# A change to a kernel

A Trainium2 kernel in raw Bass. Each change is traced through the code before it is run; then its result is given, and at the end why.

## The inputs

The reference program's inputs, by name, type and shape:

~~~text
L0_attn_x: float32 [4, 1024, 128]
L0_attn_ln_gamma: float32 [128]
L0_attn_ln_beta: float32 [128]
L0_attn_w_qkv: float32 [128, 384]
L0_attn_b_qkv: float32 [384]
L0_attn_w_out: float32 [128, 128]
L0_attn_b_out: float32 [128]
L0_ffn_Wg_s: float32 [256, 128]
L0_ffn_Wu_s: float32 [256, 128]
L0_ffn_Wd_s: float32 [128, 256]
L0_ffn_Wg: float32 [8, 256, 128]
L0_ffn_Wu: float32 [8, 256, 128]
L0_ffn_Wd: float32 [8, 128, 256]
L0_ffn_Wr: float32 [8, 128]
L0_ffn_rb: float32 [8]
L1_attn_Wq: float32 [2048, 128]
L1_attn_Wk: float32 [2048, 128]
L1_attn_Wv: float32 [2048, 128]
L1_attn_Wo: float32 [128, 2048]
L1_attn_lambda_q1: float32 [8, 128]
L1_attn_lambda_k1: float32 [8, 128]
L1_attn_lambda_q2: float32 [8, 128]
L1_attn_lambda_k2: float32 [8, 128]
L1_attn_rms_scale: float32 [256]
L1_ffn_w_gate: float32 [352, 128]
L1_ffn_w_up: float32 [352, 128]
L1_ffn_w_down: float32 [128, 352]
~~~

## The kernel

This version passes the check below. Parts that the changes do not touch are left out, as marked.

~~~python
import math
from contextlib import ExitStack
import concourse.bass as bass
from concourse import mybir
ALU = mybir.AluOpType
ACT = mybir.ActivationFunctionType
AX = mybir.AxisListType.X
F32 = mybir.dt.float32
F32R = mybir.dt.float32r
I32 = mybir.dt.int32
B, T, C = 4, 1024, 128
NT = T // 128
A_EARLY = 124384
SB_END = 229344
class Sem:
    def __init__(self, handle):
        self.handle, self.n = handle, 0
    def now(self):
        return (self, self.n)
# ... lines 20 to 23 left out
class Lane:
    def __init__(self):
        self.items, self.seen = [], {}
    def put(self, fn, waits=None, inc=None, by=1):
        for sem, value in flat(waits):
            if self.seen.get(sem, 0) < value:
                self.seen[sem] = value
                self.items.append((None, sem, value))
        self.items.append((fn, inc, by))
        if inc is not None:
            inc.n += by
            return inc.now()
        return None
# ... lines 37 to 71 left out
def layer0_attention(pg, io, g, following=()):
    nc, pe, act, dve, pool, sp = pg.nc, pg.pe, pg.act, pg.dve, pg.pool, pg.sp
    P, xres, ident, xn = g.P, g.xres, g.ident, g.xn
    SCALE = float(8.0 ** -0.5)
    NU = 4 * B
# ... lines 77 to 86 left out
    Kp, Qs = [None] * 3, [None] * 3
    for i in (1, 2):
        Kp[i] = sb(f"a_Kp{i}", [128, 4, T], F32R)
# ... lines 90 to 94 left out
    hn = sb("a_hn", [128, NT, 128])
# ... lines 96 to 100 left out
    Kp[0] = sb("a_Kp0", [128, 4, T], F32R)
    Qs[0] = sb("a_Qs0", [128, T], F32R)
    PT = [[sb(f"a_PT{j}_{i}", [128, 512]) for i in range(4)] for j in range(4)]
    Vp = [sb(f"a_Vp{i}", [128, NT * 144 + 32]) for i in range(2)]
    tq = [sb(f"a_tq{i}", [128, 512]) for i in range(2)]
    th = [sb(f"a_th{i}", [128, 512]) for i in range(2)]
# ... lines 107 to 122 left out
    s_wh = pg.sem("a_wh")
    s_ws = pg.sem("a_ws")
    s_z = pg.sem("a_z")
    s_hT = pg.sem("a_hT_pe")
    s_hTa = pg.sem("a_hT_act")
    s_hh = pg.sem("a_hh")
    s_v = pg.sem("a_v_pe")
    s_vd = pg.sem("a_v_dve")
    s_qk = pg.sem("a_qk_pe")
    s_tq = pg.sem("a_tq")
    s_th = pg.sem("a_th")
    s_qs = pg.sem("a_qs")
    s_kd = [pg.sem(f"a_kdma{i}") for i in range(3)]
    s_mm = pg.sem("a_max_pe")
    s_mx = pg.sem("a_max_dve")
    s_nm = pg.sem("a_nm")
    s_mt = pg.sem("a_mt_pe")
    s_ma = pg.sem("a_mt_act")
    s_ml = pg.sem("a_mt_dve")
    s_md = [[pg.sem(f"a_mdma{i}_{c}") for c in range(2)] for i in range(3)]
    s_st = pg.sem("a_st")
    s_ex = pg.sem("a_exp")
    s_pv = pg.sem("a_pv")
    s_oe = pg.sem("a_oe")
    s_ot = pg.sem("a_ot_pe")
    s_rc = pg.sem("a_rc")
    s_on = pg.sem("a_on")
    s_oc = pg.sem("a_oc_pe")
    s_oca = pg.sem("a_oc_act")
    s_op = pg.sem("a_op_pe")
    s_ad = pg.sem("a_add")
    s_xn = pg.sem("a_xn")
    for dst, src in ((wqk[:, :, :, :], io["wqk"]), (wv[:, :], io["wv"]), (wo[:, :], io["wo0"]),
                     (bqk[:, :, :], io["bqk"]), (msk[:, :], io["msk"]), (gb[:, :], io["gb"]),
                     (bvo[:, :, :], io["bvo"].broadcast_to([128, 2, 128]))):
        t_w = sp.put(lambda e, dst=dst, src=src: e.dma_start(dst, src), inc=s_w, by=16)
    for b in range(1, B):
        g.t_x[b] = g.load_x(b, b)
    t_kz, t_vz = {}, {}
# ... lines 162 to 168 stand in the diff
    t_hT, t_hh, t_V, t_xadd = {}, {}, {}, {}
    t_n2, t_hn, t_tr = {}, {}, {}
    xb = lambda b: xres[:, 8 * b:8 * b + 8, :]
    def residual(b, t):
        t_n2[b] = t
        def add():
            t1 = pool.put(lambda e: e.tensor_tensor(xb(b), xb(b), xn[:, :, :], ALU.add), [t], inc=s_xn)
            t_xadd[b] = pool.put(lambda e: e.tensor_tensor(
                xb(b), xb(b), bvo[:, 1, :].unsqueeze(1).to_broadcast([128, 8, 128]), ALU.add), [t1, t_w], inc=s_xn)
        pg.later(8, add)
    def norms(b):
        return (g.ln(xb(b), xn, lambda: g.t_x[b], lambda: [t_hn.get(b - 1), t_xadd.get(b - 1)],
                     lambda t: residual(b, t)) +
                g.ln(xn, hn, lambda: t_n2[b], lambda: t_tr.get(b - 1), lambda t: t_hn.update({b: t})))
    nb = sb("a_nb", [128, NT])
    s_f = [pg.sem("a_first_" + n) for n in ("dve", "pool", "act")]
    def first_norms():
        done = {}
        def stats(src, h, ready):
            for t in range(4 * h, 4 * h + 4):
                tk = dve.put(lambda e, t=t: e.bn_stats(g.st[:, t, :], src[:, t, :]), ready, inc=s_f[0])
            for t in range(4 * h, 4 * h + 4):
                ta = dve.put(lambda e, t=t: e.bn_aggr(g.mv[:, t, :], g.st[:, t, :]), [tk, *ready], inc=s_f[0])
            c = slice(4 * h, 4 * h + 4)
            tv = dve.put(lambda e: e.tensor_scalar(g.ve[:, c], g.mv[:, c, 1], 1e-5, None, ALU.add), [ta], inc=s_f[0])
            return pool.put(lambda e: e.tensor_tensor(g.rs[:, c], g.ve[:, c], g.mh[:, c], ALU.pow), [tv, g.t_mh],
                            inc=s_f[1])
        def apply(src, dst, h, rs):
            c = slice(4 * h, 4 * h + 4)
            tb = dve.put(lambda e: e.scalar_tensor_tensor(out=nb[:, c], in0=g.mv[:, c, 0], scalar=-1.0,
                                                          in1=g.rs[:, c], op0=ALU.mult, op1=ALU.mult), [rs],
                         inc=s_f[0])
            for t in range(4 * h, 4 * h + 4):
                if t % 2:
                    ta = act.put(lambda e, t=t: e.activation(dst[:, t, :], src[:, t, :], ACT.Identity,
                                                             bias=nb[:, t:t + 1], scale=g.rs[:, t:t + 1]), [tb],
                                 inc=s_f[2])
                else:
                    td = dve.put(lambda e, t=t: e.tensor_scalar(dst[:, t, :], src[:, t, :], g.mv[:, t, 0:1],
                                                                g.rs[:, t:t + 1], ALU.subtract, ALU.mult), [rs],
                                 inc=s_f[0])
# ... lines 210 to 226 stand in the diff
        for i in range(4):
            tt = pe.put(lambda e, i=i: e.transpose(ps[:, 128 * i:128 * i + 128], hn[:, 4 * c + i, :], ident),
                        [fr, t_hn[b]], inc=s_hT if i == 3 else None)
        t_tr[b] = tt
        cs = slice(512 * c, 512 * c + 512)
        for dst in (hTh[b % 2], hT):
            ta = act.put(lambda e, dst=dst: e.activation(dst[:, cs], ps, ACT.Identity, bias=gb[:, 1:2],
                                                         scale=gb[:, 0:1]),
                         [tt, t_w, t_V.get(b - 1), hfree.get(b - 2), t_hh.get((b - 1, c))], inc=s_hTa)
        ring.free[k] = t_hT[b] = ta
        t_hh[b, c] = on.put(lambda e: e.tensor_tensor(hTl[b % 2][:, cs], hT[:, cs], hTh[b % 2][:, cs].bitcast(F32),
                                                      ALU.subtract), [ta, hfree.get(b - 2)],
                            inc=s_hh if on is pool else s_f[0])
    def values(b, r):
        k, ps, fr = ring.take()
        for i in range(4):
            tt = pe.put(lambda e, i=i: e.matmul(ps[:, 128 * i:128 * i + 128],
                                                hT[:, (4 * r + i) * 128:(4 * r + i + 1) * 128], wv[:, :],
                                                start=True, stop=True),
                        [fr, t_hT[b], t_w], inc=s_v if i == 3 else None)
        dst = Vp[b % 2][:, 0:NT * 144].rearrange("p (t h d) -> p t h d", t=NT, d=9)[:, 4 * r:4 * r + 4, :, 0:8]
        src = ps.rearrange("p (t h d) -> p t h d", t=4, d=8)
        bv = bvo[:, 0, :].rearrange("p (h d) -> p h d", d=8)
        for i in range(4):
            td = dve.put(lambda e, i=i: e.tensor_tensor(dst[:, i], src[:, i], bv, ALU.add),
                         [tt, t_vz[b % 2], t_pv.get(4 * b - 5)], inc=s_vd)
        ring.free[k] = td
        t_V[b] = td
    t_Q, t_K, t_K0 = {}, {0: None}, {}
    t_pv, t_st, t_m = {}, {}, {}
    tqr = Ring([0, 1])
    def project(u, w, c, on=pool):
        b, gr = divmod(u, 4)
        s_t, s_q = (s_th, s_qs) if on is pool else (s_f[0], s_f[0])
        k, ps, fr = ring.take()
        cs = slice(512 * c, 512 * c + 512)
        passes = ((wqkh, hTh), (wqkh, hTl), (wqkl, hTh))
        for i, (a, h) in enumerate(passes):
            tt = pe.put(lambda e, i=i, a=a, h=h: e.matmul(ps, a[:, w, gr, :], h[b % 2][:, cs],
                                                          start=(i == 0), stop=(i == 2)),
                        [fr, *t_ws, t_hh[b, c]], inc=s_qk if i == 2 else None)
        hfree[b] = tt
        q, _, _ = tqr.take()
        ta = act.put(lambda e: e.activation(tq[q][:, :], ps, ACT.Identity, bias=bqk[:, w, gr:gr + 1]),
                     [tt, tqr.free[q]], inc=s_tq)
        ring.free[k] = ta
        before = t_st.get(u - 3) if w == 0 else s_kd[(u - 2) % 3].now() if u >= 2 else None
        dst = Qs[u % 3] if w == 0 else Kc[u % 2]
        tp = on.put(lambda e: e.tensor_scalar(th[q][:, :].bitcast(F32R), tq[q][:, :], 1.0, 0.0,
                                              ALU.mult, ALU.add), [ta], inc=s_t)
        tp = on.put(lambda e: e.tensor_scalar(th[q][:, :], th[q][:, :], msk[:, w:w + 1], 0.0,
                                              ALU.mult, ALU.add), [tp], inc=s_t)
        if u == 0 and w:
            both = []
# ... lines 281 to 287 stand in the diff
        tqr.free[q] = tp = on.put(lambda e: e.tensor_tensor(dst[:, cs], th[q][:, :], tq[q][:, :], ALU.add),
                                  [tp, before], inc=s_q)
        if w == 0:
            t_Q[u, c] = tp
        elif c == 1:
            for j in range(4):
                sp.put(lambda e, j=j: e.dma_start(Kp[u % 3][32 * j:32 * j + 32, j, :].bitcast(F32),
                                                  Kc[u % 2][32 * j:32 * j + 32, :].bitcast(F32)),
                       [tp, t_kz[u % 3], t_st.get(u - 3)], inc=s_kd[u % 3], by=16)
            t_K[u] = s_kd[u % 3].now()
    def maxima(u, t, j, half):
        k, ps, fr = ring.take()
        fr = [fr, t_K0[j, half]] if u == 0 else fr
        tt = pe.put(lambda e: e.matmul(ps, Qs[u % 3][:, 128 * t:128 * t + 128],
                                       Kp[u % 3][:, j, 512 * half:512 * half + 512], start=True, stop=True),
                    [fr, t_Q[u, t // 4], t_K[u]], inc=s_mm)
        ring.free[k] = dve.put(lambda e: e.tensor_reduce(mx2[u % 2][:, 16 * (t // 4) + 4 * j + t % 4, half:half + 1], ps,
                                                         AX, ALU.max),
                               [tt, t_m.get((u - 2, t // 4, "nm"))], inc=s_mx)
    def maxima_row1(u, c):
        t_m[u, c, "nm"] = dve.put(lambda e: e.tensor_reduce(nm[u % 2][c][:, :], mx2[u % 2][:, 16 * c:16 * c + 16, :],
                                                            AX, ALU.max, negate=True),
                                  [s_mx.now(), t_m.get((u - 2, c, "pe"))], inc=s_nm)
    def maxima_row2(u, c):
        k, ps, fr = ring.take()
        t_m[u, c, "pe"] = pe.put(lambda e: e.transpose(ps[0:16, 0:128], nm[u % 2][c][:, :], ident),
                                 [fr, t_m[u, c, "nm"]], inc=s_mt)
        m = mT[u % 2][c]
        ta = act.put(lambda e: e.activation(m[:, 0, :], ps[0:16, 0:128], ACT.Copy),
                     [t_m[u, c, "pe"], t_m.get((u - 2, c))], inc=s_ma)
        ring.free[k] = t2 = act.put(lambda e: e.activation(m[:, 1, :].bitcast(F32), ps[0:16, 0:128], ACT.Copy),
                                    inc=s_ma)
        def low():
            td = dve.put(lambda e: e.tensor_tensor(m[:, 1, :], m[:, 1, :].bitcast(F32), m[:, 0, :].bitcast(F32),
                                                   ALU.subtract), [t2], inc=s_ml)
            for j in range(4):
                for r in range(2):
                    t_m[u, c] = sp.put(lambda e, j=j, r=r: e.dma_start(
                        Qs[u % 3][32 * j + 24 + r:32 * j + 25 + r, 512 * c:512 * c + 512].bitcast(F32).rearrange(
                            "p (t q) -> p t q", t=4),
                        m[4 * j:4 * j + 4, r, :].bitcast(F32)),
                        [td, s_mm.now()], inc=s_md[u % 3][c], by=16)
# ... lines 330 to 332 left out
    def scores(u, hs, j):
        c, kt = divmod(hs, 8)
        k, ps, fr = st_ring.take()
        t_st[u] = tt = pe.put(lambda e: e.matmul(ps, Kp[u % 3][:, j, 128 * kt:128 * kt + 128],
# ... lines 337 to 341 left out
    def sums(u, hs):
        b, gr = divmod(u, 4)
        c, kt = divmod(hs, 8)
        for j in range(4):
            at = 144 * kt + 9 * (4 * gr + j)
            tt = pe.put(lambda e, j=j, at=at: e.matmul(O[32 * j:32 * j + 32, :], Vp[b % 2][:, at:at + 32],
# ... lines 348 to 356 left out
    def divide(u, r):
# ... lines 358 to 360 left out
        for i in range(4):
            tt = pe.put(lambda e, i=i: e.transpose(ps[:, 128 * i:128 * i + 128],
                                                   OT[:, (4 * r + i) * 128:(4 * r + i + 1) * 128], ident),
                        [fr, t_oe[u, r]], inc=s_ot if i == 3 else None)
        t_ot[u, r] = tt
        v = ps.rearrange("p (t j d) -> p t j d", t=4, j=4)
        t1 = dve.put(lambda e: e.reciprocal(rc[r][:, :, :], v[:, :, :, 8]), [tt], inc=s_rc)
        dst = Oa[:, 4 * r:4 * r + 4, 32 * gr:32 * gr + 32].rearrange("p t (j d) -> p t j d", j=4)
        td = dve.put(lambda e: e.tensor_tensor(dst, v[:, :, :, 0:8],
                                               rc[r][:, :, :].unsqueeze(3).to_broadcast([128, 4, 4, 8]), ALU.mult),
                     [t1, t_oc.get((b - 1, r))], inc=s_on)
        ring.free[k] = td
        t_on[u, r] = td
    t_oca, t_op = {}, {}
    def turn_o(b, r):
        k, ps, fr = ring.take()
        for i in range(4):
            tt = pe.put(lambda e, i=i: e.transpose(ps[:, 128 * i:128 * i + 128], Oa[:, 4 * r + i, :], ident),
                        [fr, t_on[4 * b + 3, r]], inc=s_oc if i == 3 else None)
        t_oc[b, r] = tt
        t_oca[b, r] = ring.free[k] = act.put(lambda e: e.activation(Oc[:, 512 * r:512 * r + 512], ps, ACT.Copy),
                                             [tt, t_op.get((b - 1, r))], inc=s_oca)
    def out_project(b, r):
        k, ps, fr = ring.take()
        for i in range(4):
            tt = pe.put(lambda e, i=i: e.matmul(ps[:, 128 * i:128 * i + 128],
                                                Oc[:, (4 * r + i) * 128:(4 * r + i + 1) * 128], wo[:, :],
                                                start=True, stop=True),
                        [fr, t_oca[b, r], t_w], inc=s_op if i == 3 else None)
        t_op[b, r] = tt
        xs = xres[:, 8 * b + 4 * r:8 * b + 4 * r + 4, :].rearrange("p t c -> p (t c)")
        g.t_x1[b, r] = ring.free[k] = dve.put(lambda e: e.tensor_tensor(xs, ps, xs, ALU.add),
                                              [tt, t_xadd[b]], inc=s_ad)
    DELTA = 2
    LAG = 4 + DELTA
    hooks = {}
    def hook(s, slot, fn, *a):
        hooks.setdefault((s + slot // 8, slot % 8), []).append((fn, a))
    t0 = first_norms()
# ... lines 400 to 407 stand in the diff
    for u in range(NU):
        b, gr = divmod(u, 4)
        s0 = 8 * u
        if gr == 1 and b + 1 < B:
            for i, f in enumerate(norms(b + 1)):
                hook(s0, 5 * i + 4 * (i // 10), f)
            for c in range(2):
                hook(s0 + 15 + c, 3, turn_h, b + 1, c)
                hook(s0 + 19 + c, 3, values, b + 1, c)
        if u + 1 < NU:
            for i, (w, c) in enumerate(((1, 0), (1, 1), (0, 0), (0, 1))):
                hook(s0 + 2 + i, 1, project, u + 1, w, c)
        for c in range(2):
            hook(s0 + 3 + 4 * c, 7, maxima_row1, u, c)
            hook(s0 + 4 + 4 * c, 2, maxima_row2, u, c)
        e0 = s0 + LAG
        for r in range(2):
            hook(e0 + 5 + 4 * r, 1, divide, u, r)
            if gr == 3:
                hook(e0 + 6 + 4 * r, 1, turn_o, b, r)
                hook(e0 + 7 + 4 * r, 1, out_project, b, r)
    g.a_early_free = lambda: [t_st[13], t_st[14], hfree[3], t_V[3], t_xadd[3], t_tr[3], s_kd[1].now(),
                              s_kd[0].now(), s_kd[2].now()]
    nxt = iter(following)
    for s in range(8 * NU + LAG + 2):
        for i in range(8):
# ... lines 434 to 440 stand in the diff
            if i % 4 == 1 and 0 <= up < NU:
                sums(up, m_p // 4)
            for fn, a in hooks.get((s, i), ()):
                fn(*a)
            if ue == NU - 1:
                for fn in next(nxt, ()):
                    fn()
            pg.tick()
    g.kp0_free = lambda: t_st[NU - 1]
    g.a_free = lambda: [t_oe[NU - 1, 0], t_oe[NU - 1, 1], t_st[NU - 1], s_ad.now(), s_rc.now()]
    g.bank_free = {0: st_ring.free[0], 1: st_ring.free[1], 2: st_ring.free[2], 4: t_oe[NU - 1, 1]}
    return [fn_a for k in sorted(hooks) if k[0] > s for fn_a in hooks[k]]
NE, NI = 9, 256
class Moe:
    LAG = 3
    def __init__(self, pg, io, g):
        self.pg, self.io, self.g = pg, io, g
        top = g.free_from
        def sb(name, shape, dt=F32):
            nonlocal top
            n = 4
            for d in shape[1:]:
                n *= d
            t = pg.at("b_" + name, shape, dt, top)
            top += (n + 31) // 32 * 32
            g.high = max(g.high, top)
            return t
        self.wh = sb("wh", [128, NE, 768], F32R)
        self.wl = sb("wl", [128, NE, 768], F32R)
        g.b_stg = top
        self.stg = [sb(f"stg{i}", [128, 768]) for i in range(3)]
        top = g.b_stg + 2 * 5120
        self.xh, self.xl = [None] * 2, [None] * 2
        for i in range(2):
            self.xh[i] = sb(f"xh{i}", [128, T], F32R)
            self.xl[i] = sb(f"xl{i}", [128, T], F32R)
        self.wr = sb("wr", [128, 8])
        self.wrh = sb("wrh", [128, 8], F32R)
# ... lines 479 to 487 left out
        self.xn = g.xn
# ... lines 489 to 497 left out
        for n in ("w", "wsplit", "xT_pe", "xh", "xl", "r_pe", "r", "r_act", "cw_pe", "cw_act", "cwd", "gate",
                  "up", "sg", "sc", "hf", "hh", "hl", "dn", "y", "yt", "add"):
# ... lines 500 to 528 left out
    def norm(self, b):
        g = self.g
        def done(t):
            self.t_n, g.t_xn = t, []
        return [(f, ()) for f in g.ln(g.xres[:, 8 * b:8 * b + 8, :], g.xn, lambda: [g.t_x1[b, 0], g.t_x1[b, 1]],
                                      lambda: [g.t_xn, g.a_early_free()], done, self.pg.dve)]
    def turn_x(self, b, c):
        pe, act, dve, g = self.pg.pe, self.pg.act, self.pg.dve, self.g
        k, ps, fr = g.ring.take()
        for i in range(4):
            tt = pe.put(lambda e, i=i: e.transpose(ps[:, 128 * i:128 * i + 128], self.xn[:, 4 * c + i, :], g.ident),
                        [fr, self.t_n], inc=self.s["xT_pe"] if i == 3 else None)
        g.t_xn.append(tt)
        cs = slice(512 * c, 512 * c + 512)
        ta = act.put(lambda e: e.activation(self.xh[b % 2][:, cs], ps, ACT.Copy),
                     [tt, self.t_xuse.get(b - 2), *(g.a_early_free() if b == 0 else ())], inc=self.s["xh"])
        g.ring.free[k] = self.t_x[b, c] = dve.put(
            lambda e: e.tensor_tensor(self.xl[b % 2][:, cs], ps, self.xh[b % 2][:, cs].bitcast(F32), ALU.subtract),
            [ta, self.t_xuse.get(b - 2)], inc=self.s["xl"])
    def route(self, b, c):
# ... lines 549 to 551 left out
        for i in range(4):
            cs = slice(512 * c + 128 * i, 512 * c + 128 * i + 128)
            for n, (x, w) in enumerate(passes):
                tt = pe.put(lambda e, i=i, n=n, x=x, w=w, cs=cs: e.matmul(
                    ps[:, 8 * i:8 * i + 8], x[b % 2][:, cs], w[:, :], start=(n == 0), stop=(n == 2)),
                    [fr, self.t_x[b, c], self.t_wr], inc=self.s["r_pe"] if (i, n) == (3, 2) else None)
        g.ring.free[k] = self.t_rp[b, c] = dve.put(lambda e: e.tensor_tensor(
            self.rt[0][:, 4 * c:4 * c + 4, :], ps[:, 0:32].rearrange("p (t x) -> p t x", t=4),
            self.rb[:, :].unsqueeze(1).to_broadcast([128, 4, 8]), ALU.add), [tt], inc=self.s["r"])
    def choose(self, b):
# ... lines 562 to 567 left out
        def step(fn, *w):
            return dve.put(fn, [s.now(), *w], inc=s)
# ... lines 570 to 577 left out
        chain = ([lambda: step(lambda e: e.tensor_scalar(R[1], R[1], 1.0, None, ALU.add), ta),
                  lambda: step(lambda e: e.reciprocal(R[1], R[1]))] + first(R[1], R[2]) +
                 [lambda: step(lambda e: e.scalar_tensor_tensor(out=R[3], in0=R[2], scalar=-2.0, in1=R[1],
                                                                op0=ALU.mult, op1=ALU.add))] + first(R[3], R[4]) +
                 [lambda: step(lambda e: e.tensor_tensor(R[2], R[2], R[4], ALU.add)), last])
# ... lines 583 to 597 left out
        before = [self.t_scr, self.t_cwuse.get((b - 1, c)), (g.a_free() if c else g.kp0_free()) if b == 0 else None]
        for s, (at, end) in zip(self.s["cwb"][c], ((0, 1), (1, 3), (3, 8))):
# ... lines 600 to 606 left out
    def run(self, tail=(), extra=()):
        pg, g = self.pg, self.g
        pe, act, dve, pool = pg.pe, pg.act, pg.dve, pg.pool
        P = g.P
# ... lines 611 to 621 left out
        def item(n):
            q, m = divmod(n, 2 * NE)
            b, c, x, i = q // 2, q % 2, m // 2, m % 2
            cs = slice(512 * c, 512 * c + 512)
            k, (pg_, pu), fr = pairs.take()
            passes = ((self.wh, self.xh), (self.wl, self.xh), (self.wh, self.xl))
            for half, ps, s in ((0, pg_, self.s["gate"]), (256, pu, self.s["up"])):
                at = half + 128 * i
                for j, (w, v) in enumerate(passes):
                    tt = pe.put(lambda e, ps=ps, j=j, w=w, v=v, at=at: e.matmul(
                        ps, w[:, x, at:at + 128], v[b % 2][:, cs], start=(j == 0), stop=(j == 2)),
# ... lines 633 to 638 left out
            tp = ta
            if x:
                self.t_cwuse[b, c] = tp = pool.put(lambda e: e.tensor_tensor(
                    self.sg[n % 3][:, :], self.sg[n % 3][:, :], self.cwB[c][:, x - 1, :], ALU.mult),
                    [ta, self.t_cw[b, c, x]], inc=self.s["sc"])
            todo["hf"] = (k, pu, ta, tp, tt)
        def product(n):
            k, pu, ta, tp, tt = todo["hf"]
            t_hf[n] = dve.put(lambda e: e.tensor_tensor(self.hf[n % 3][:, :], self.sg[n % 3][:, :], pu, ALU.mult),
                              [tp, tt, t_h.get((n - 3, "hh")), fence], inc=self.s["hf"])
            pairs.free[k] = [ta, t_hf[n]]
        def halves(n):
            th = act.put(lambda e: e.activation(self.hh[n % 4][:, :], self.hf[n % 3][:, :], ACT.Copy),
                         [t_hf[n], t_dn.get(n - 4), fence], inc=self.s["hh"])
            t_h[n, "hh"] = th
            t_h[n] = dve.put(lambda e: e.tensor_tensor(self.hl[n % 4][:, :], self.hf[n % 3][:, :],
                                                       self.hh[n % 4][:, :].bitcast(F32), ALU.subtract),
                             [th, t_dn.get(n - 4)], inc=self.s["hl"])
# ... lines 657 to 668 left out
        def finish(q):
# ... lines 670 to 677 left out
            g.ring.free[k] = g.t_x2[b, c] = dve.put(lambda e: e.tensor_tensor(xs, ps, xs, ALU.add), [tt],
                                                    inc=self.s["add"])
        N = 2 * B * 2 * NE
        hooks = {}
        def hook(n, fn, *a):
            hooks.setdefault(n, []).append((fn, a))
        for k, (fn, a) in enumerate(tail):
            hook(2 * k + 1, fn, *a)
        for q in range(2 * B):
            hook(18 * q + 22, finish, q)
        for b in range(1, B):
            m = 36 * (b - 1)
            for k, (fn, a) in zip((*range(2, 12), 14, 16, 18, 20, 21, 27), self.prepare(b)):
                hook(m + k, fn, *a)
            hook(m + 30, self.load_cw, b, 0)
            hook(m + 37, self.load_cw, b, 1)
        for n, fn, a in extra:
            hook(n, fn, *a)
# ... lines 696 to 712 left out
        g.b_free = lambda: [t_dn[N - 1], g.t_x2[B - 1, 1], t_tr[2 * B - 1], t_hf[N - 1], t_h[N - 1], self.s["sc"].now(),
                            self.s["r"].now(), self.s["cw_act"].now(), self.s["cwd"].now()]
# ... lines 715 to 725 left out
        for at, (fn, a) in zip((*range(10, 30, 2), 33, 36, 40, 42, 45, 58), self.prepare(0)):
# ... lines 727 to 729 left out
class Diff:
    def __init__(self, pg, io, g, at_w, at_x0, at_t, at_rest, at_end):
# ... lines 732 to 773 left out
        self.t1 = [[sb(f"T{i}{j}", [128, 2, 256], F32R) for i in "hl"] for j in range(2)]
# ... lines 775 to 781 left out
        self.tf = [pg.plain(t[1]) for t in self.t1]
        self.xf = [pg.plain(x[1]) for x in self.X]
        self.s = {}
        for n in ("w0", "lam", "lam_act", "lam_pe", "lmn", "wsc", "wm_pe", "wm", "wma", "xT_pe", "xT", "xTl", "xk", "T_pe", "T", "Tl",
                  "S", "nm", "ex", "cc", "D", "Dd", "tr", "dh", "dl", "pv", "yh", "yl", "og", "sq", "yg", "f", "fp", "add"):
# ... lines 787 to 791 left out
        self.use_bank = ("turn_weights", "turn_down", "turn_x", "gate", "up", "turn_h", "down")
    def small(self):
# ... lines 794 to 801 left out
        t = dve.put(lambda e: e.tensor_reduce(self.le[:, :], v[:, :, 0], AX, ALU.add), [s.now()], inc=s)
        dve.put(lambda e: e.memset(self.lam[:, 1, :], 1.0), [s.now()], inc=s)
        self.t_le = t
    def small_exp(self):
# ... lines 806 to 808 left out
        t = dve.put(lambda e: e.scalar_tensor_tensor(out=self.ld[:, :], in0=self.le[:, 0:1], scalar=LI,
                                                     in1=self.le[:, 1:2], op0=ALU.add, op1=ALU.subtract), [t], inc=s)
# ... lines 811 to 829 left out
    def fold(self, h):
# ... lines 831 to 842 left out
        t1 = act.put(lambda e: e.activation(self.mh[:, h, :], ps[:, 0:256], ACT.Copy, scale=f), [tt, self.first()],
# ... lines 844 to 857 left out
    def norm(self, b):
        g = self.g
        def done(t):
            self.t_n, g.t_xn = t, []
        return [(f, ()) for f in g.ln(g.xres[:, 8 * b:8 * b + 8, :], g.xn, lambda: [g.t_x2[b, 0], g.t_x2[b, 1]],
                                      lambda: g.t_xn, done, None if b else self.pg.dve)]
    def turn_x(self, b, c):
# ... lines 865 to 867 left out
        for i in range(4):
            tt = pe.put(lambda e, i=i: e.transpose(ps[:, 128 * i:128 * i + 128], g.xn[:, 4 * c + i, :], g.ident),
                        [fr, self.t_n], inc=self.s["xT_pe"] if i == 3 else None)
        cs = slice(512 * c, 512 * c + 512)
        before = [self.t_xuse.get(b - 2), self.fence0() if b == 0 else self.fence1()]
        act.put(lambda e: e.activation(xth[:, cs], ps, ACT.Copy), [tt, *before], inc=self.s["xT"])
        g.ring.free[k] = t2 = act.put(lambda e: e.activation(xf[:, cs], ps, ACT.Copy),
                                      inc=self.s["xT"])
        g.t_xn.append(tt)
        def low():
            self.t_x[b, c] = dve.put(lambda e: e.tensor_tensor(xtl[:, cs], xf[:, cs],
                                                               xth[:, cs].bitcast(F32), ALU.subtract), [t2],
                                     inc=self.s["xTl"])
        self.pg.later(1, low)
    def keep_x(self, b, part=None):
        act, dve, g = self.pg.act, self.pg.dve, self.g
        xv = g.xn[:, :, :].rearrange("p t d -> p (t d)")
        before = [self.t_n, self.t_xkuse, self.fence0() if b == 0 else []]
        for c in range(2) if part is None else [part]:
            cs = slice(512 * c, 512 * c + 512)
            tk = act.put(lambda e, cs=cs: e.activation(self.xkh[:, cs], xv[:, cs], ACT.Copy), before, inc=self.s["xk"])
            self.t_xk[b, c] = td = dve.put(lambda e, cs=cs: e.tensor_tensor(self.xkl[:, cs], xv[:, cs], self.xkh[:, cs].bitcast(F32),
                                                                          ALU.subtract), [tk], inc=self.s["xTl"])
        g.t_xn.append(td)
    def project(self, v):
        pe, act, dve, g = self.pg.pe, self.pg.act, self.pg.dve, self.g
        b, p, h = v // 32, v // 8 % 4, v % 8
        xth, xtl = self.X[b % 2]
        k, ps, fr = g.ring.take()
        cs = slice(256 * p, 256 * p + 256)
        for s in range(2):
            for i, (m, x) in enumerate(((self.mh, xth), (self.ml, xth), (self.mh, xtl))):
                tt = pe.put(lambda e, i=i, m=m, x=x, s=s: e.matmul(
                    ps[:, 256 * s:256 * s + 256], m[:, h, 128 * s:128 * s + 128], x[:, cs],
                    start=(i == 0), stop=(i == 2)),
                    [fr, self.t_w[h], self.t_x[b, p // 2]], inc=self.s["T_pe"] if (s, i) == (1, 2) else None)
        hi, lo, full = [t[:, :, :].rearrange("p s q -> p (s q)") for t in (*self.t1[v % 2], self.tf[v % 2])]
        before = [self.t_S.get(v - 2), self.fence_t()]
        t1 = act.put(lambda e: e.activation(hi, ps, ACT.Copy), [tt, *before], inc=self.s["T"])
        g.ring.free[k] = t2 = act.put(lambda e: e.activation(full, ps, ACT.Copy), inc=self.s["T"])
        def low():
            self.t_T[v] = self.pg.pool.put(lambda e: e.tensor_tensor(lo, full, hi.bitcast(F32), ALU.subtract), [t2],
                                  inc=self.s["Tl"])
        self.pg.later(1, low)
    def run(self, before, extra=()):
# ... lines 913 to 922 left out
        P, X = self.P, self.X
        t_nm, t_ex, t_cc, t_D, t_tr, t_dl, t_dh = {}, {}, {}, {}, {}, {}, {}
        t_pv, t_yh, t_yl, t_og, t_sq, t_yg, t_f, t_add, t_fv = {}, {}, {}, {}, {}, {}, {}, {}, {}
        def score(n, s):
            v, b = n // 2, n // 64
            Th, Tl = self.t1[v % 2]
# ... lines 929 to 951 left out
        def combine(n):
            u, t = divmod(n, 8)
            h = n // 2 % 8
            t1 = dve.put(lambda e: e.reciprocal(self.rr[:, n % 4, 0:1], self.sm[u % 2][:, 1, t:t + 1]),
                         [t_ex[n, 1]], inc=self.s["cc"])
            t2 = dve.put(lambda e: e.tensor_scalar(self.rr[:, n % 4, 1:2], self.sm[u % 2][:, 0, t:t + 1],
                                                   self.nlam[:, h:h + 1], self.rr[:, n % 4, 0:1], ALU.mult, ALU.mult),
                         [t1, t_D.get(n - 4), self.t_nlam], inc=self.s["cc"])
            parts = [(pool, "D", 0, T)] if n < NTAU - 1 else [(dve, "Dd", 0, T // 2), (pool, "D", T // 2, T)]
            t_D[n] = []
            for eng, sem, at, end in parts:
                p0, p1 = [P[s][n % 4][:, at:end] for s in range(2)]
                t3 = eng.put(lambda e, p1=p1: e.tensor_scalar(p1, p1, self.rr[:, n % 4, 1:2], 0.0, ALU.mult, ALU.add),
                             [t2], inc=self.s[sem])
                t_D[n].append(eng.put(lambda e, p0=p0, p1=p1: e.tensor_tensor(p0, p0, p1, ALU.add), [t3],
# ... lines 967 to 1019 left out
        def factor(u, at=0, end=8):
            r = slice(at, end)
            F, s1, q = self.ff[u % 2], self.sm[u % 2][:, 0, r], self.ssq[u % 2]
            ta = dve.put(lambda e: e.scalar_tensor_tensor(out=F[:, 0, r], in0=s1, scalar=1e-5, in1=s1, op0=ALU.mult,
                                                          op1=ALU.mult), [t_sq[8 * u + end - 1], t_f.get(u - 2)],
                         inc=self.s["f"])
            t_fv[u] = dve.put(lambda e: e.scalar_tensor_tensor(out=F[:, 1, r], in0=q[:, r], scalar=1.0 / 256,
                                                               in1=F[:, 0, r], op0=ALU.mult, op1=ALU.add), [ta],
# ... lines 1028 to 1030 left out
        def add(u, k):
            b, p = u // 8, u // 2 % 4
            F = self.ff[u % 2]
            for t in (2 * k, 2 * k + 1):
                xs = g.xres[:, 8 * b + 2 * p + t % 2, :]
                t_add[u, t] = dve.put(lambda e, t=t, xs=xs: e.scalar_tensor_tensor(
                    out=xs, in0=self.YG[u % 2][:, t, :], scalar=F[:, 2, t:t + 1], in1=xs, op0=ALU.mult, op1=ALU.add),
                    [t_f[u], t_yg[8 * u + t], t_add.get((u, t - 2)), t_add.get((u - 1, 6 + t % 2))],
                    inc=self.s["add"])
# ... lines 1040 to 1043 left out
        def hook(n, fn, *a):
            hooks.setdefault(n, []).append((fn, a))
        for v in range(1, 32 * B):
            early.setdefault(2 * v - 2, []).append((self.project, (v,)))
        for u in range(8 * B - 1):
            hook(8 * u + 15, factor, u)
            for k in range(4):
                hook(8 * u + 16 + k / 2, add, u, k)
        hook(8 * u + 21, factor, u + 1, 0, 6)
        for k in range(3):
            hook(8 * u + 22 + k / 2, add, u + 1, k)
        hook(8 * u + 23, factor, u + 1, 6, 8)
        hook(8 * u + 23.5, add, u + 1, 3)
        for b in range(1, B):
            for k, (fn, a) in enumerate(self.prepare(b)):
                if k < 10:
                    hook(64 * b - 18 + k, fn, *a)
                else:
                    early.setdefault(64 * b - 7 + 2 * (k - 10), []).append((fn, a))
            hook(64 * b + 4.5, self.keep_x, b, 0)
            hook(64 * b + 5, self.keep_x, b, 1)
        for n, fn, a in extra:
            if fn.__name__ in self.use_bank:
                early.setdefault(n, []).append((fn, a))
            else:
                hook(n, fn, *a)
        before = iter(before)
# ... lines 1071 to 1099 left out
    def in_moe(self):
        out = [(16, self.small, ()), (19, self.small_exp, ()), (24, self.small2, ())]
        at = [30, 33, 44, 66, 69, 80, 102, 105]
# ... lines 1103 to 1106 left out
        out += [(137, self.project, (0,)), (138, self.keep_x, (0,))]
# ... lines 1108 to 1111 left out
class Ffn:
    def __init__(self, pg, io, g):
# ... lines 1114 to 1143 left out
        for n in ("w", "q", "qp", "qd", "ln", "lnp", "x_pe", "xh", "xl", "gu", "g", "sg", "h", "h_pe", "hT", "dn", "add",
# ... lines 1145 to 1147 left out
    def quant(self, src, rows, nb, i, dst, ready, done, at=0, on=None):
        dve, pool = self.pg.dve, on or self.pg.pool
# ... lines 1150 to 1160 left out
        def largest():
            last[:] = [s.now()]
            step(lambda e: e.tensor_reduce(mx, blk(src), AX, ALU.max, apply_absolute_value=True), ready())
        def snap(op):
            last.append(pool.put(lambda e: e.tensor_tensor(tn, tn, tc, op), last,
                                 inc=self.s["qd"] if on is dve else self.s["qp"]))
        return [
# ... lines 1168 to 1175 left out
            lambda: snap(ALU.add),
            lambda: snap(ALU.subtract),
            lambda: done(step(lambda e: e.tensor_tensor(blk(dst), blk(tn), wide(sc), ALU.mult)))]
    def load_weights(self):
        g, sp = self.g, self.pg.sp
        for t in range(3):
            r = min(128, NF - 128 * t)
            for j, n in enumerate(("w_gate", "w_up")):
                sp.put(lambda e, t=t, j=j, r=r, n=n: e.dma_start(g.xn[0:r, 2 * t + j, :],
# ... lines 1185 to 1188 left out
    def weight_chores(self):
        g, out = self.g, [(9, self.load_weights)]
        for k in range(4):
            r = min(128, NF - 128 * k)
            v = g.xn[0:r, 2 * k:2 * k + 2, :].rearrange("p j d -> p (j d)") if k < 3 else self.h[:, 0, :]
# ... lines 1194 to 1198 left out
    def turn_weights(self, t):
# ... lines 1200 to 1202 left out
        for j in range(2):
            tt = pe.put(lambda e, j=j: e.transpose(ps[:, r * j:r * j + r], g.xn[0:r, 2 * t + j, :],
# ... lines 1205 to 1217 left out
    def last_pair(self, j):
        pe, act, dve, pool, sp = self.pg.pe, self.pg.act, self.pg.dve, self.pg.pool, self.pg.sp
        g, t = self.g, self.t
        two = range(2)
        x = [g.xres[:, 2 * j + i, :] for i in two]
        ln, tx, th, tr, tg, tu, tk = {}, {}, {}, {}, {}, {}, {}
# ... lines 1224 to 1229 left out
        for i in two:
            tk[i] = dve.put(lambda e, i=i: e.tensor_scalar(self.vr[:, 0, i:i + 1], self.mv[:, i, 1:2], 1e-5, None,
                                                           ALU.add), [tk[i]], inc=self.s["ln"])
# ... lines 1233 to 1244 left out
        for i in two:
            self.turn_h(i)
# ... lines 1247 to 1264 left out
        for i in two:
            kk, ps, tt = tu[i]
            g.ring.free[kk] = th[i] = self.times_up(i, ps, tk[i], tt)
        q = [self.quant(self.h[:, i, :], 128, 22, 1, self.h[:, i, :], lambda i=i: th[i],
# ... lines 1269 to 1274 left out
        for i in two:
# ... lines 1276 to 1282 left out
            ta = dve.put(lambda e, i=i, ps=ps: e.tensor_tensor(x[i], ps[:, 0:128], x[i], ALU.add), [tt],
                         inc=self.s["add"])
# ... lines 1285 to 1300 left out
    def norm1(self, j):
# ... lines 1302 to 1306 left out
        for i in range(2):
            tk = dve.put(lambda e, i=i: e.bn_aggr(self.mv[:, i, :], self.st[:, i, :]), [self.s["ln"].now()],
                         inc=self.s["ln"])
        tk = dve.put(lambda e: e.tensor_scalar(self.vr[:, 0, :], self.mv[:, :, 1], 1e-5, None, ALU.add), [tk],
                     inc=self.s["ln"])
        t["rs"] = pool.put(lambda e: e.tensor_tensor(self.vr[:, 1, :], self.vr[:, 0, :], g.mh[:, 0:2], ALU.pow),
                           [tk, t.get("ln")], inc=self.s["lnp"])
    def norm2(self, j):
        dve, g, t = self.pg.dve, self.g, self.t
        for i in range(2):
            tk = dve.put(lambda e, i=i: e.tensor_scalar(self.x[:, i, :], g.xres[:, 2 * j + i, :], self.mv[:, i, 0:1],
                                                        self.vr[:, 1, i:i + 1], ALU.subtract, ALU.mult),
                         [t["rs"], t.get("x_pe")], inc=self.s["ln"])
# ... lines 1320 to 1346 left out
    def double_silu(self, i, ps, *ready):
        return self.pg.dve.put(lambda e: e.scalar_tensor_tensor(
            out=self.h[:, i, :], in0=self.h[:, i, :], scalar=1.0, in1=ps[:, 0:NF], op0=ALU.add, op1=ALU.mult),
# ... lines 1350 to 1367 left out
    def turn_h(self, i):
        self.t["hT", i] = self.turn_h_into(i, self.hT[i], self.t["hq"], self.t.get("dn"))
    def down(self, j):
# ... lines 1371 to 1380 left out
        g.ring.free[kk] = ta = dve.put(lambda e: e.tensor_tensor(
            xs, ps[:, 0:256].rearrange("p (i c) -> p i c", i=2), xs, ALU.add), [tt], inc=self.s["add"])
        sp.put(lambda e: e.dma_start(self.out[j // 4, 256 * (j % 4):256 * (j % 4) + 256, :].rearrange(
            "(i p) c -> p i c", p=128), xs), [ta], inc=self.s["out"], by=16)
    def in_attention(self):
        out = [(w[0], w[1], w[2:]) for w in self.weight_chores()]
        for j in range(4 * B - 1):
# ... lines 1388 to 1395 left out
            steps = [(self.norm1, j), (self.norm2, j), None, (self.turn_x, j), (self.gate, 0), (self.gate, 1),
                     (self.up, 0), (self.up, 1), None, (self.turn_h, 0), (self.turn_h, 1), (self.down, j)]
# ... lines 1398 to 1404 left out
def build(nc, io, out, upto=4):
    with ExitStack() as ctx:
        pg = Prog(nc, ctx)
        g = Ctx()
        g.P = ctx.enter_context(nc.psum_tensor("P", [128, 8, 512], F32))
# ... lines 1410 to 1425 left out
        g.rs = sb("ln_rs", [128, NT])
        g.mh = sb("ln_mh", [128, NT])
        g.xn = sb("xn", [128, NT, 128])
# ... lines 1429 to 1433 left out
        def load_x(b, s, at=0, end=8):
# ... lines 1435 to 1443 left out
        g.t_rs = None
        g.t_lnrd = None
        def ln(src, dst, ready, before, done, on=None):
            def stats(k):
                for t in (2 * k, 2 * k + 1):
                    g.t_st = dve.put(lambda e, t=t: e.bn_stats(g.st[:, t, :], src[:, t, :]), [ready()], inc=s_ln)
            def gather(k):
                for t in range(4 * k, 4 * k + 4):
                    ta = dve.put(lambda e, t=t: e.bn_aggr(g.mv[:, t, :], g.st[:, t, :]), [g.t_st, g.t_lnrd],
                                 inc=s_ln)
                if k == 1:
                    tv = dve.put(lambda e: e.tensor_scalar(g.ve[:, :], g.mv[:, :, 1], 1e-5, None, ALU.add),
                                 [ta, g.t_rs], inc=s_ln)
                    g.t_rs = pool.put(lambda e: e.tensor_tensor(g.rs[:, :], g.ve[:, :], g.mh[:, :], ALU.pow),
                                      [tv, t_mh, g.t_lnrd], inc=s_rs)
            def apply(k):
                for t in (2 * k, 2 * k + 1):
                    g.t_lnrd = (on or pool).put(lambda e, t=t: e.tensor_scalar(
                        dst[:, t, :], src[:, t, :], g.mv[:, t, 0:1], g.rs[:, t:t + 1], ALU.subtract, ALU.mult),
                        [g.t_rs, before()], inc=s_ln2)
                if k == 3:
                    done(g.t_lnrd)
            return [lambda f=f, k=k: f(k) for f, n in ((stats, 4), (gather, 2), (apply, 4)) for k in range(n)]
        g.ln = ln
        pe.seen[s_id] = 16
# ... lines 1469 to 1472 left out
        done = g.t_x1
# ... lines 1474 to 1476 left out
        else:
# ... lines 1478 to 1481 left out
            if att:
                att.first = lambda: [g.a_free(), moe.s["wsplit"].now()]
                att.fence0 = lambda: [moe.t_cwuse[B - 1, 0]]
                att.fence_t = lambda: [moe.t_xuse[2], att.s["wm"].now(), att.s["wm_pe"].now()]
# ... lines 1486 to 1491 left out
            done = g.t_x2
            if att:
# ... lines 1494 to 1499 left out
                done = g.t_x3
                if ffn:
                    done = None
        s_out = pg.sem("out") if done else ffn.s["out"]
        for b in range(B if done else 0):
            sp.put(lambda e, b=b: e.dma_start(out[b].rearrange("(t p) c -> p t c", p=128),
                                              g.xres[:, 8 * b:8 * b + 8, :]),
                   [done.get((b, i)) for i in range(4)], inc=s_out, by=16)
# ... lines 1508 to 1574 left out
~~~

## The check

Each version is built for the chip and then run in the instruction-level simulator with its race detector on. The run must end, and the outputs must be finite and agree with the reference within bounds. A version can fail by a data race, a semaphore race, a deadlock, NaN or inf, wrong values, a read of memory that it has not written, or a refusal by the build. The simulator fills memory that was never written with NaN and refuses most reads of bytes that still belong to an earlier tile. The race detector takes semaphore waits and drains, with what follows from them, as order. Queue order serves between TensorE's matmuls and transposes, except in the row-tile case below; on another engine it does not order a compute instruction's write after an earlier compute instruction's read, whatever the distance. It also counts as data races, when nothing orders them, two engines on one PSUM bank and 32-partition quadrant, reads included; two matmuls from different row tiles of one tiling mode into one bank and quadrant; and two Pool instructions in which different Q7 cores both read or both write the same 16 partitions, the cores being counted from each operand's start partition. A wait on an engine's compute instruction covers its earlier compute instructions. Most reads of SBUF or PSUM bytes last written under another tensor's name are refused, padding included.

## Change 1, to the kernel above

~~~diff
--- before.py
+++ after.py
@@ -162,7 +162,7 @@
     def zero(i):
         t_kz[i] = pool.put(lambda e: e.memset(Kp[i][:, :, :].bitcast(F32), 0.0), inc=s_z)
     def one(i):
-        t_vz[i] = pool.put(lambda e: e.memset(Vp[i][:, :], 1.0), inc=s_z)
+        t_vz[i] = pool.put(lambda e: e.memset(Vp[i][:, :], 1.0), [s_qs.now()], inc=s_z)
     zero(0)
     t_ws = []
     hfree = {}
@@ -210,17 +210,17 @@
             return [ta, td]
         x = xb(0)
         rs = [stats(x, h, g.t_x[0][h]) for h in range(2)]
-        for h in range(2):
-            done[h] = apply(x, xn, h, rs[h])
-            rs[h] = stats(xn, h, done[h])
+        done[0] = apply(x, xn, 0, rs[0])
+        rs[0] = stats(xn, 0, done[0])
+        done[1] = apply(x, xn, 1, rs[1])
+        t_hn[0] = apply(xn, hn, 0, rs[0])
+        rs[1] = stats(xn, 1, done[1])
         t_wh = act.put(lambda e: e.activation(wqkh[:, :, :, :], wqk[:, :, :, :], ACT.Copy), [t_w], inc=s_wh)
         t_ws[:] = [dve.put(lambda e: e.tensor_tensor(wqkl[:, :, :, :], wqk[:, :, :, :],
                                                      wqkh[:, :, :, :].bitcast(F32), ALU.subtract), [t_wh], inc=s_ws)]
-        rs = [apply(xn, hn, h, rs[h]) for h in range(2)]
-        for h in range(2):
-            t_hn[0] = rs[h]
-            turn_h(0, h, dve)
-        g.t_rs, g.t_lnrd = s_f[1].now(), rs[1]
+        turn_h(0, 0, dve)
+        t_hn[0] = apply(xn, hn, 1, rs[1])
+        g.t_rs, g.t_lnrd = s_f[1].now(), t_hn[0]
         return done[0] + done[1]
     def turn_h(b, c, on=pool):
         k, ps, fr = ring.take()
@@ -281,7 +281,7 @@
             for j in range(4):
                 r = slice(32 * j, 32 * j + 32)
                 t_K0[j, c] = (pool if j > 1 else dve).put(lambda e, j=j, r=r: e.tensor_tensor(
-                    Kp[0][r, j, cs], th[q][r, :], tq[q][r, :], ALU.add), [tp, t_kz[0]], inc=s_qs if j > 1 else s_f[0])
+                    Kp[0][r, j, cs], th[q][r, :], tq[q][r, :], ALU.add), [tp, s_z.now()], inc=s_qs if j > 1 else s_f[0])
                 both.append(t_K0[j, c])
             tqr.free[q] = both
             return
@@ -400,8 +400,11 @@
     for i in range(2):
         hook(i, 2, one, i)
         hook(2 + i, 2, zero, i + 1)
-    for w, c, on in ((1, 0, dve), (1, 1, dve), (0, 0, dve), (0, 1, pool)):
-        project(0, w, c, on)
+    for w in (1, 0):
+        project(0, w, 0, dve)
+    hook(0, 2, turn_h, 0, 1, dve)
+    hook(0, 6, project, 0, 1, 1, dve)
+    hook(1, 2, project, 0, 0, 1)
     residual(0, t0)
     for c in range(2):
         hook(2 + c, 5, values, 0, c)
@@ -434,7 +437,9 @@
             um, m = divmod(8 * s + i, 64)
             ue, m_e = divmod(8 * (s - LAG) + i, 64)
             up, m_p = divmod(8 * (s - LAG - 1) + i, 64)
-            if um < NU:
+            if um == 0 and m < 32:
+                maxima(0, m // 4 % 4, m % 4, m // 16)
+            elif um < NU:
                 maxima(um, m // 8, m // 2 % 4, m % 2)
             if 0 <= ue < NU:
                 scores(ue, m_e // 4, m_e % 4)
~~~

### Trace

1. Hunks.
- H1: the `Vp[i]` memset gains the wait `s_qs.now()`.
- H2: `first_norms` is reordered; `turn_h(0, 1)` leaves it. Touches `nb`, `g.rs`, `g.mv`, `xn`, `hn`, `s_f`, `t_hn[0]`.
- H3: the `Kp[0]` writes wait on `s_z.now()` in place of `t_kz[0]`.
- H4: the prologue projects only c=0. `turn_h(0,1)` goes to hook (0,2), `project(0,1,1)` to (0,6), `project(0,0,1)` to (1,2). `residual(0, t0)` keeps its place.
- H5: a new order of `maxima` for um=0, m<32.

2. H2, Python order. In `first_norms`: stats(x,0), stats(x,1), apply(x,xn,0), stats(xn,0), apply(x,xn,1), apply(xn,hn,0), stats(xn,1), `wqkh`, `wqkl`, turn_h(0,0), apply(xn,hn,1).

Is `nb` rewritten under a read? The `tb` of apply(xn,hn,0) writes `nb[:, 0:4]`, read earlier by ACT in apply(x,xn,0). It waits on rs[0] (Pool pow), which follows `tv`, `bn_aggr` and `*ready` = done[0] = [ta, td]. That `ta` is the last ACT read, so the chain orders it. Half 1 closes the same way through stats(xn,1) with done[1].

Is `g.mv[:, 4:8]` overwritten under apply(x,xn,1)? The `bn_aggr` of stats(xn,1) waits on `[tk, *ready]` with done[1], whose `td` covers the earlier DVE reads including `tb`. `g.rs[:, 4:8]` is written by Pool after that chain. The halves use disjoint columns, so the interleaving adds no overlap.

3. `t_hn[0]` is read when turn_h is called. turn_h(0,0) sees the half-0 apply and reads `hn[:, 0:4]`. turn_h(0,1) at hook (0,2) sees the half-1 apply and reads `hn[:, 4:8]`. Both pairings are right. `g.t_rs = s_f[1].now()` is 4, after all four pows. `g.t_lnrd` is the last apply: its `td` (t=6) covers earlier DVE reads, its `ta` (t=7) the ACT reads.

4. H5, keys. For m=0..15: t = m//4 % 4 = 0..3, j = m%4, half 0. For m=16..31: the same t and j, half 1. The old set for m<32 was t=0..3, j=0..3, half 0..1, so the 32 triples are the same. m=32..63 gives t=4..7 as before.
- m=0 (s=0,i=0) needs `t_K0[0,0]`, `t_Q[0,0]`: set in the prologue.
- m=16 (s=2,i=0) needs `t_K0[0,1]`: set at (0,6).
- m=32 (s=4,i=0) needs `t_Q[0,1]`: set at (1,2).
- `project(0,1,1)` at (0,6) needs `t_hh[0,1]`: set at (0,2).
- `values(0,0)` at (2,5) needs `t_hT[0]` and `t_vz[0]`: set at (0,2); the token is the c=1 ACT write, which covers c=0.
- `maxima_row1(0,0)` at (3,7) runs after m=31 and reads `mx2[0][:, 0:16, :]`; index 4j+t covers 0..15 in both halves.
No key is missing and no column is unwritten.

5. H3 and H1, semaphores. `s_z` counts: zero(0)=1, one(0)=2 at (0,2), one(1)=3 at (1,2), zero(1), zero(2) at s=2,3. project(0,1,0) waits s_z≥1, equal to `t_kz[0]`. project(0,1,1) at (0,6) waits s_z≥2, which covers 1, and that memset is earlier in the Pool list. `s_qs` is incremented only by Pool: 2 after project(0,1,0), 4 after (0,6), 5 after (1,2). one(0) waits 2; one(1) is hooked before the project at (1,2) and waits 4.

Purpose: the `Kp[0][r, j, cs]` writes for j=2,3 start at partitions 64 and 96, so their Q7 cores are counted from there, while a memset writes all 128 partitions. The wait on `s_qs` puts each memset after those writes, and the wait on `s_z` puts the later writes after one(0). All waits point at instructions already put, so no cycle forms.

6. The first Pool operations after project(0,1,1). Is project(0,0,1) on Pool ordered after the sliced instructions at (0,6)? `tqr` order: q=0 (0,1,0), q=1 (0,0,0), q=0 (0,1,1), q=1 (0,0,1). Its ACT write of `tq[1]` waits `tqr.free[1]`, the DVE add of (0,0,0). Its first Pool instruction waits only on `ta`, but one(1) stands before it in the Pool list with the wait s_qs≥4, which covers both sliced instructions. For q=0 at (0,6), `tqr.free[0]` is `both`, so the ACT write of `tq[0]` and then the DVE write of `th[0]` follow all four readers.

7. `residual(0, t0)`. `pg.later(8, add)` defers two Pool adds on full partitions with waits `[t]` = done[0]+done[1] and `[t1, t_w]`. The code of `pg.later` and `pg.tick` is left out. With one tick per slot, 8 ticks end at about (0,7), which places the adds in the Pool list after project(0,1,1) at (0,6) and before one(1) at (1,2).

Do they conflict with the sliced writes? The Pool list there reads: one(0); `Kp[0][64:96, 2, 512:1024]` (s_qs=3); `Kp[0][96:128, 3, 512:1024]` (s_qs=4); add of `xb(0)` and `xn`; add of `bvo`; one(1). The first add reads and writes partitions 0..127 from start 0, so partitions 64..79 go to core 4. The j=2 instruction starts at 64, so under the stated counting partitions 64..79 go to core 0. Different cores read and write the same 16 partitions. The add waits on s_f[2] and s_f[0] values from `first_norms`, long before; neither follows s_qs 3 or 4. The sliced instructions wait on `tp` (DVE) and s_z, nothing from `s_xn`. The Trainium skill, GPSIMD Engine Reference, states that consecutive Pool instructions are no barrier between Q7 cores. Nothing printed orders the pair.

In the earlier version the Pool project(0,0,1) came before the loop; its sliced predecessors were covered through `tqr.free[q]`: order q=0,1,0,1 gave (0,0,1) q=1 with `both` of (0,1,1), so `ta` carried s_qs≥4 into the Pool lane ahead of the adds. In the new order q=1 carries only a DVE token, and that project is put after the adds.

If the adds fell instead before (0,6), the sliced writes wait on s_z≥2 only, which does not cover a later `s_xn` add; if before (0,2), one(0) covers them through s_z=2, though the first add would then follow the c=0 sliced writes with no `s_qs` wait. Only a position after one(1), at tick 11 or later, is ordered on both sides, and 8 ticks do not reach it.

8. The two sliced instructions among themselves touch partitions 64..95 and 96..127, disjoint.

9. PSUM ring. The moved turn_h and project calls take a slot with `ring.take()` and wait on `fr`; each sets `ring.free[k]`. In turn_h only ACT reads `ps`. The `hTl` write on DVE waits on `ta`. `residual` writes `xb(0)` after done[0]+done[1], which cover the reads of x by applies and stats. No space, shape or operand changes.

10. Weighing. H2, H5 and the ring close by their waits. H1 and H3 order the memsets against the sliced Pool writes. The pair that stays open is the deferred `xb(0) + xn` add on Pool against the j=2,3 writes of project(0,1,1): no wait on `s_qs` lies between them, on any schedule. Its position rests on the count 8 and one `pg.tick()` per slot. The forecast is a data race under the Q7 core rule.

Verdict before the run: it fails with a data race (chance of passing: 20 in 100).

### Result

The version failed with a data race.

~~~text
RaceCondition: Serialization hazard (Pool instruction with Q7 core 0 reading SBUF partitions 64-79 then Pool instruction with Q7 core 4 reading SBUF partitions 64-79): the earlier instruction is Pool instruction #14 and engine Pool is only synchronized with Pool instructions through #13 when the current instruction issues; two Q7 cores both reading, or both writing, the same 16 SBUF partitions at the same time can corrupt data and hang the Pool engine (seen on trn2 hardware). Make the Pool engine wait for the earlier instruction's completion before it issues the current one.
Earlier instruction:
I-18750 :  PL TensorTensor wait:S[a_z]>=2 out=[dt.float32r@a_Kp0_114_set+264704:[[4096, 32], [1, 512]]] in=[dt.float32@a_th0_136_set+32768:[[512, 32], [1, 512]], dt.float32@a_tq0_134_set+32768:[[512, 32], [1, 512]]] op=AluOpType.add  update:S[a_qs]++1
Current instruction:
I-18754 :  PL TensorTensor wait:S[a_first_act]>=4 out=[dt.float32@xres_49_set:[[4096, 128], [1, 1024]]] in=[dt.float32@xres_49_set:[[4096, 128], [1, 1024]], dt.float32@xn_56_set:[[1024, 128], [1, 1024]]] op=AluOpType.add  update:S[a_xn]++1
~~~

## Trying a fix

Step 7 found this: Pool #14 is the j=2 `Kp[0]` write of `project(0, 1, 1)`, core 0 on partitions 64-79; I-18754 is the first residual add, core 4 there. The add needs a wait on `s_qs`, taken when it is put; that covers j=3 too.

~~~diff
--- before.py
+++ after.py
@@ -173,5 +173,5 @@
         t_n2[b] = t
         def add():
-            t1 = pool.put(lambda e: e.tensor_tensor(xb(b), xb(b), xn[:, :, :], ALU.add), [t], inc=s_xn)
+            t1 = pool.put(lambda e: e.tensor_tensor(xb(b), xb(b), xn[:, :, :], ALU.add), [t, s_qs.now()], inc=s_xn)
             t_xadd[b] = pool.put(lambda e: e.tensor_tensor(
                 xb(b), xb(b), bvo[:, 1, :].unsqueeze(1).to_broadcast([128, 8, 128]), ALU.add), [t1, t_w], inc=s_xn)
~~~

When the first add is put, `s_qs` stands at 4, so both sliced writes finish before it; the second add follows `t1`. Every `s_qs` increment is by Pool and already stands earlier in its list, so the wait makes no cycle and later increments follow it. Later batches gain a similarly safe wait. The remaining risk is a fault in the reordered prologue that this race hid; the traced waits there close. Chance of passing: 87 in 100.

The patched version passed the check.

The run confirms the cure: the added wait puts a completion between the sliced writes and the first add, and the check ends with no second fault. The patched version was not run on a chip. The order of change 1 stays whole. The wait gives up overlap between those Q7 cores; for later batches, whose Pool projections are unsliced, it is more order than this fault needs.

## Why change 1 failed

The deciding rule is that of the check and the message: two Q7 cores may not both read, or both write, the same 16 partitions unordered, the cores being counted from each operand's start partition. Queue order on Pool does not supply that order; a completion wait does.

In the passing kernel the Pool `project(0, 0, 1)` preceded the add; its `ta` waited on `tqr.free[q]`, the `both` list of the c=1 slices.

This run does not show harm on a chip. The message says that the pattern can corrupt data and hang the Pool engine, as seen on trn2 hardware.

The trace in hindsight. Step 7 decided it: it named the slice, the add, the cores and the lost `tqr.free[q]` cover. It rested on the left-out `pg.later` and `pg.tick`; the message settles that the add follows the c=1 slice. Step 10's "on any schedule" is false: as step 7 says, an add put after one(1) would be ordered by that memset's wait on `s_qs`. Steps 6 and 7 assumed the left-out `Ring` order; `a_th0` and `a_tq0` in I-18750 confirm q=0, and `a_z>=2` confirms step 5's count. The j=3 slice that step 10 also named likely races the same way (not reported); `s_qs` at 4 covers it in the patched version.

To carry over. When Pool compute instructions whose operands start at different partitions change places, list the Pool instructions before and after them on the same partitions, deferred `pg.later` ones included. Where different Q7 cores, counted from each operand's start, both read or both write the same 16 partitions, check that a completion wait, direct or through another engine, or an explicit drain orders the pair. Check also whether the old cover came through a ring token that the new order hands to another call.
